# First version of a pre-norm GNN layer in raw engine blocks: table build, gathered edge messages with a segmented running max, cross-partition carry repair and node update

A Trainium2 kernel in raw Bass, reviewed for correctness before it was run.

## The reference

~~~python
import numpy as np
import jax
import jax.numpy as jnp
def _softmax(x, axis=-1):
    return jax.nn.softmax(x, axis=axis)
def _gelu(x):
    return jax.nn.gelu(x, approximate=True)
def _silu(x):
    return jax.nn.silu(x)
def _sigmoid(x):
    return jax.nn.sigmoid(x)
def _layernorm(x, axis=-1, eps=1e-05):
    m = jnp.mean(x, axis=axis, keepdims=True)
    v = jnp.var(x, axis=axis, keepdims=True)
    return (x - m) / jnp.sqrt(v + eps)
def _scatter_add(tgt, idx, src, axis=0):
    return tgt.at[idx].add(src)
def _segment_sum(src, seg, n):
    return jax.ops.segment_sum(src, seg, n)
kernel_name = 'mk_gnn_preln_d1_gnn_r8_6dfd7c'
def setup_inputs(seed: int=0):
    np.random.seed(seed)
    _w = jnp.asarray
    def _rec_inputs():
        import jax
        import jax.numpy as jnp
        _gk = jax.random.key(seed)
        x = -0.000202 + 1 * jax.random.normal(jax.random.fold_in(_gk, 1), (6250, 128), jnp.float32)
        _s = jax.random.randint(jax.random.fold_in(_gk, 2), (50000,), 0, 6250, jnp.int32)
        _d = jax.random.randint(jax.random.fold_in(_gk, 3), (50000,), 0, 6250, jnp.int32)
        _loop = jnp.arange(6250, dtype=jnp.int32)
        src = jnp.concatenate([_s, _d, _loop])
        dst = jnp.concatenate([_d, _s, _loop])
        _o = jnp.argsort(dst, stable=True)
        src = src[_o]
        dst = dst[_o]
        edge_weight = jax.random.uniform(jax.random.fold_in(_gk, 12), (106250,), jnp.float32, 0.0, 1)
        return (x, src, dst, edge_weight)
    x, src, dst, edge_weight = _rec_inputs()
    def _L0_gnn_setup():
        import jax, jax.numpy as jnp
        import numpy as np
        N_NODES = 6250
        N_EDGES = 100000
        HID = 128
        key = jax.random.key(seed)
        ks = jax.random.split(key, 10)
        s_msg = 1.0 / np.sqrt(2 * HID + 1)
        s_u1 = 1.0 / np.sqrt(2 * HID)
        s_u2 = 1.0 / np.sqrt(HID)
        return {'z': jax.random.normal(ks[0], (N_NODES, HID), dtype=jnp.float32), 'edge_weight': jax.random.uniform(ks[1], (N_EDGES,), dtype=jnp.float32), 'edge_src': jax.random.randint(ks[2], (N_EDGES,), 0, N_NODES), 'edge_dst': jax.random.randint(ks[3], (N_EDGES,), 0, N_NODES), 'Wm': jax.random.normal(ks[4], (2 * HID + 1, HID), dtype=jnp.float32) * s_msg, 'bm': jax.random.normal(ks[5], (HID,), dtype=jnp.float32) * s_msg, 'W1': jax.random.normal(ks[6], (2 * HID, HID), dtype=jnp.float32) * s_u1, 'b1': jax.random.normal(ks[7], (HID,), dtype=jnp.float32) * s_u1, 'W2': jax.random.normal(ks[8], (HID, HID), dtype=jnp.float32) * s_u2, 'b2': jax.random.normal(ks[9], (HID,), dtype=jnp.float32) * s_u2}
    _L0_gnn_all = _L0_gnn_setup()
    _L0_gnn_in = {k: v for k, v in _L0_gnn_all.items() if k in ('Wm', 'bm', 'W1', 'b1', 'W2', 'b2')}
    del _L0_gnn_all
    return {'x': x, 'src': src, 'dst': dst, 'edge_weight': edge_weight, 'L0_gnn_Wm': _L0_gnn_in['Wm'], 'L0_gnn_bm': _L0_gnn_in['bm'], 'L0_gnn_W1': _L0_gnn_in['W1'], 'L0_gnn_b1': _L0_gnn_in['b1'], 'L0_gnn_W2': _L0_gnn_in['W2'], 'L0_gnn_b2': _L0_gnn_in['b2']}
def reference(x, src, dst, edge_weight, L0_gnn_Wm, L0_gnn_bm, L0_gnn_W1, L0_gnn_b1, L0_gnn_W2, L0_gnn_b2):
    import jax
    import jax.numpy as jnp
    def _L0_gnn_ref(z, edge_weight, edge_src, edge_dst, Wm, bm, W1, b1, W2, b2):
        import jax, jax.numpy as jnp
        import numpy as np
        N_NODES = 6250
        N_EDGES = 100000
        HID = 128
        n, H = z.shape
        Wd, Ws, ww = (Wm[:H], Wm[H:2 * H], Wm[2 * H])
        msgs = z[edge_dst] @ Wd + z[edge_src] @ Ws + edge_weight[:, None] * ww[None, :] + bm
        agg = jax.ops.segment_max(msgs, edge_dst, num_segments=n)
        deg = jax.ops.segment_sum(jnp.ones_like(edge_weight), edge_dst, num_segments=n)
        agg = jnp.where(deg[:, None] > 0, agg, jnp.zeros((), dtype=z.dtype))
        W1a, W1b = (W1[:H], W1[H:])
        hidden = jax.nn.relu(z @ W1a + agg @ W1b + b1)
        return hidden @ W2 + b2
    h = jnp.maximum(_layernorm(x, axis=-1), 0.0)
    x = x + _L0_gnn_ref(h, edge_weight, src, dst, L0_gnn_Wm, L0_gnn_bm, L0_gnn_W1, L0_gnn_b1, L0_gnn_W2, L0_gnn_b2)
    return x
_drawn_inputs = setup_inputs
def setup_inputs(seed=0):
    import zlib
    import numpy as np
    out = dict(_drawn_inputs(seed))
    spreads = {}
    factors = {'edge_weight': 7.744}
    for name, (base, spread) in spreads.items():
        noise = np.random.default_rng([zlib.crc32(name.encode()), seed]).standard_normal(out[name].shape)
        drawn = base * np.exp(spread * noise) if base else spread * noise
        out[name] = jnp.asarray(drawn.astype(out[name].dtype))
    for name, factor in factors.items():
        out[name] = (out[name] * factor).astype(out[name].dtype)
    return out
~~~

## The kernel

A first version; none has passed the check yet.

The kernel normalises the nodes, builds q = h·Ws as a DRAM table and keeps p = h·Wd in SBUF. It then gathers q for each edge and takes a running maximum down every partition's sorted edges, restarting at each new destination. The last edge of each node is found by counting row heads and then entries within one row. A node whose edges cross a partition boundary receives its carry through a one-hot matmul. A four-tile pipeline then does the two-layer update and the residual, with every order between engines given by hand-placed semaphores.

~~~python
from contextlib import ExitStack
import concourse.bass as bass
from concourse import mybir
F32 = mybir.dt.float32
I32 = mybir.dt.int32
ALU = mybir.AluOpType
ACT = mybir.ActivationFunctionType
P = 128
D = 128
N_NODES = 6250
N_EDGES = 106250
NT = -(-N_NODES // P)
NN = P * NT
G = 8
SLOTS = 4
PER_LOOP = G * SLOTS
CH = -(-N_EDGES // (P * PER_LOOP)) * PER_LOOP
NE = P * CH
LOOPS = CH // PER_LOOP
ROW = 256
HEADS = NE // ROW
SB_ = 5
NS = NT + 1
NSB = NS // SB_
TG = 7
NTG = NT // TG
UG = 4
NUG = -(-NT // UG)
LAST_UG = NT - (NUG - 1) * UG
LIMIT = 3.4028234663852886e38
HUGE = 2.0 ** 127
EPS = 1e-5
OPS = 2 * G
assert NT % TG == 0 and NE % ROW == 0 and NS % (2 * SB_) == 0 and NTG % 2 == 1 and NUG % 2 == 1
def build(nc, x, src, dst, ew, Wm, bm, W1, b1, W2, b2, q_tab, m_tab, out):
    ctx = ExitStack()
    with ctx:
        def sb(name, shape, dt=F32):
            return ctx.enter_context(nc.sbuf_tensor(name, shape, dt))
        def sem(name):
            return ctx.enter_context(nc.semaphore(name))
        xs = sb("xs", [P, NT, D])
        hT = sb("hT", [P, NT * P])
        pm = sb("pm", [P, NT, D])
        rows = sb("rows", [P, NS, ROW], I32)
        src_sb = sb("src_sb", [P, CH], I32)
        dst_sb = sb("dst_sb", [P, CH], I32)
        w_sb = sb("w_sb", [P, CH])
        keep = sb("keep", [P, CH])
        gath = sb("gath", [P, SLOTS, G, D])
        runm = sb("runm", [P, SLOTS, G, D])
        xn = gath[:, 0:2, 0:TG, :]
        hring = runm[:, 0:2, 0:TG, :].rearrange("p s t f -> p s (t f)")
        q_sb = runm[:, 2, 0:TG, :]
        ident = sb("ident", [P, P])
        wsd = sb("wsd", [P, 2 * D])
        w1a = sb("w1a", [P, D])
        w1b = sb("w1b", [P, D])
        w2 = sb("w2", [P, D])
        ww_b = sb("ww_b", [P, D])
        b2_b = sb("b2_b", [P, D])
        bm_b = sb("bm_b", [P, D])
        b1_col = sb("b1_col", [P, 1])
        ones = sb("ones", [P, ROW])
        minus_huge = sb("minus_huge", [1, 1])
        head_row = sb("head_row", [1, HEADS], I32)
        head_f = sb("head_f", [1, HEADS])
        heads = sb("heads", [P, HEADS])
        node_id = sb("node_id", [P, NS])
        tile_step = sb("tile_step", [P, P])
        minus_t = sb("minus_t", [P, NT])
        junk = sb("junk", [P, 2, HEADS])
        cnt = sb("cnt", [P, NS])
        cnt2 = sb("cnt2", [P, NS])
        row_f = sb("row_f", [P, NS])
        row_i = sb("row_i", [P, NS], I32)
        row_idx = sb("row_idx", [P, 2, SB_], I32)
        src_idx = sb("src_idx", [P, 2, PER_LOOP // 2], I32)
        last_idx = sb("last_idx", [P, 2, UG], I32)
        last_f = sb("last_f", [P, NS])
        last_i = sb("last_i", [P, NS], I32)
        has = sb("has", [P, NT])
        stats = sb("stats", [P, NT, 6])
        mv = sb("mv", [P, NT, 2])
        std = sb("std", [P, NT])
        rstd = sb("rstd", [P, NT])
        eps_col = sb("eps_col", [P, 1])
        ends = sb("ends", [P, 4], I32)
        ends_f = sb("ends_f", [P, 4])
        flag = sb("flag", [P, 4])
        key_t = sb("key_t", [P, NT])
        cmask = sb("cmask", [P, P])
        cmask_T = sb("cmask_T", [P, P])
        ct = sb("ct", [P, P + 1])
        cprev = sb("cprev", [P, D])
        huge_col = sb("huge_col", [P, 1])
        spare = rows[:, :, :].rearrange("p s r -> p (s r)").bitcast(F32)
        spare = spare[:, 0:8 * UG * D].rearrange("p (n j f) -> p n j f", n=8, f=D)
        onehot = spare[:, 0, :, :]
        mmax = spare[:, 1, :, :]
        agg = spare[:, 2:4, :, :]
        aggT = spare[:, 4:6, :, :].rearrange("p s j f -> p s (j f)")
        hidT = spare[:, 6:8, :, :].rearrange("p s j f -> p s (j f)")
        ps = ctx.enter_context(nc.psum_tensor("ps", [P, 8, 512], F32))
        ps_xT = [ps[:, 2 * i:2 * i + 2, :].rearrange("p b c -> p (b c)") for i in range(2)]
        ps_qp = ps[:, 4:8, :].rearrange("p b c -> p (b c)").rearrange("p (t c) -> p t c", c=2 * D)
        ps_heads = ps[:, 0, 0:HEADS]
        ps_cmask = ps[:, 1, 0:P]
        ps_F = ps[:, 2, 0:P]
        ps_C = ps[:, 3, 0:P]
        ps_fix = ps[:, 0, :].rearrange("p (j f) -> p j f", f=D)
        ps_neg = ps[:, 1, 0:UG]
        ps_aggT = [ps[:, 2 + i, :] for i in range(2)]
        ps_hid = [ps[:, 4 + i, :] for i in range(2)]
        ps_out = [ps[:, 6 + i, :].rearrange("p (j f) -> p j f", f=D) for i in range(2)]
        const_made = sem("const_made")
        ident_zero = sem("ident_zero")
        ends_clear = sem("ends_clear")
        head_in = sem("head_in")
        x_in = sem("x_in")
        weights_in = sem("weights_in")
        edges_in = sem("edges_in")
        ends_in = sem("ends_in")
        heads_cast = sem("heads_cast")
        heads_spread = sem("heads_spread")
        counted = sem("counted")
        row_ready = sem("row_ready")
        row_idx_made = sem("row_idx_made")
        rows_in = [sem(f"rows_in{i}") for i in range(2)]
        src_idx_made = [sem(f"src_idx_made{i}") for i in range(2)]
        last_idx_made = sem("last_idx_made")
        std_made = sem("std_made")
        normed = sem("normed")
        xT_made = sem("xT_made")
        h_made = sem("h_made")
        h_kept = [sem(f"h_kept{i}") for i in range(2)]
        qp_made = sem("qp_made")
        q_taken = sem("q_taken")
        p_taken = sem("p_taken")
        q_stored = sem("q_stored")
        edge_step = sem("edge_step")
        gathered = [sem(f"gathered{i}") for i in range(SLOTS)]
        m_stored = [sem(f"m_stored{i}") for i in range(SLOTS)]
        cmask_spread = sem("cmask_spread")
        F_turned = sem("F_turned")
        carry_step = sem("carry_step")
        C_turned = sem("C_turned")
        carry_ready = sem("carry_ready")
        onehot_made = sem("onehot_made")
        fix_made = sem("fix_made")
        m_gathered = [[sem(f"m_gathered{s}_{j}") for j in range(UG)] for s in range(2)]
        joined = sem("joined")
        agg_made = sem("agg_made")
        aggT_made = sem("aggT_made")
        aggT_kept = sem("aggT_kept")
        hid_made = sem("hid_made")
        hid_kept = sem("hid_kept")
        out_made = sem("out_made")
        res_made = sem("res_made")
        res_stored = sem("res_stored")
        block = ctx.enter_context(nc.Block())
        stat_step = sem("stat_step")
        mv_step = sem("mv_step")
        rstd_made = sem("rstd_made")
        prep = sem("prep")
        cmask_made = sem("cmask_made")
        last_made = sem("last_made")
        m_rows = m_tab.rearrange("(p j) f -> p j f", p=P)
        q_rows = q_tab.rearrange("(p t) f -> p t f", p=P)
        out_rows = out.rearrange("(p t) f -> p t f", p=P)
        CONSTS = 11
        WEIGHTS = 9
        def over_tiles(row):
            return row[:, :].rearrange("p (t f) -> p t f", t=1).broadcast_to([P, NT, D])
        @block.sync
        def _(sp):
            with nc.allow_non_contiguous_dma(reason="one entry of each row"):
                sp.dma_start(head_row[:, :], dst.rearrange("(a r) -> a r", r=ROW)[:, 0:1].rearrange(
                    "a r -> r a")).then_inc(head_in, 16)
            sp.dma_start(xs[:, :, :], x.rearrange("(p t) f -> p t f", p=P)).then_inc(x_in, 16)
            sp.dma_start(src_sb[:, :], src.rearrange("(p j) -> p j", p=P)).then_inc(edges_in, 16)
            sp.dma_start(dst_sb[:, :], dst.rearrange("(p j) -> p j", p=P)).then_inc(edges_in, 16)
            sp.dma_start(w_sb[:, :], ew.rearrange("(p j) -> p j", p=P)).then_inc(edges_in, 16)
            def table_group(g, slot):
                sp.wait_ge(h_made, g + 1)
                sp.dma_start(hT[:, bass.ds(g * (TG * P), TG * P)], hring[:, slot, :]).then_inc(h_kept[slot], 16)
                sp.wait_ge(q_taken, g + 1)
                sp.dma_start(q_rows[:, bass.ds(g * TG, TG), :], q_sb[:, :, :]).then_inc(q_stored, 16)
            with sp.Fori(0, NTG // 2) as i:
                table_group(2 * i, 0)
                table_group(2 * i + 1, 1)
            table_group(NTG - 1, 0)
            with sp.Fori(0, LOOPS) as i:
                for s in range(SLOTS):
                    sp.wait_ge(edge_step, i * (OPS * SLOTS) + OPS * (s + 1))
                    sp.dma_start(m_rows[:, bass.ds(i * PER_LOOP + s * G, G), :],
                                 runm[:, s, :, :]).then_inc(m_stored[s], 16)
            def update_group(g, n):
                sp.wait_ge(res_made, g + 1)
                sp.dma_start(out_rows[:, bass.ds(g * UG, n), :],
                             xs[:, bass.ds(g * UG, n), :]).then_inc(res_stored, 16)
            with sp.Fori(0, NUG - 1) as g:
                update_group(g, UG)
            update_group(NUG - 1, LAST_UG)
            sp.wait_ge(res_stored, 16 * NUG)
        @block.gpsimd
        def _(pool):
            pool.iota(node_id[:, :], [[1, NS]], base=-1, channel_multiplier=NT,
                      allow_small_or_imprecise_dtypes=True).then_inc(const_made, 1)
            pool.memset(ones[:, :], 1.0).then_inc(const_made, 1)
            pool.memset(ends[:, :], -1).then_inc(ends_clear, 1)
            pool.memset(eps_col[:, :], EPS).then_inc(const_made, 1)
            pool.memset(ident[:, :], 0.0).then_inc(ident_zero, 1)
            pool.wait_ge(ident_zero, 1)
            pool.affine_select(out=ident[:, :], in_=ident[:, :], compare_op=ALU.not_equal, fill=1.0, base=0,
                               pattern=[[-1, P]], channel_multiplier=1).then_inc(const_made, 1)
            pool.iota(tile_step[:, :], [[NT, P]], base=0, channel_multiplier=0,
                      allow_small_or_imprecise_dtypes=True).then_inc(const_made, 1)
            pool.iota(minus_t[:, :], [[-1, NT]], base=0, channel_multiplier=0,
                      allow_small_or_imprecise_dtypes=True).then_inc(const_made, 1)
            pool.memset(minus_huge[:, :], -HUGE).then_inc(const_made, 1)
            pool.memset(keep[:, 0:1], -LIMIT).then_inc(const_made, 1)
            pool.memset(runm[:, SLOTS - 1, G - 1, :], 0.0).then_inc(const_made, 1)
            pool.memset(ct[:, 0:1], 0.0).then_inc(const_made, 1)
            pool.memset(huge_col[:, :], HUGE).then_inc(const_made, 1)
            dst_rows = dst.rearrange("(a r) -> a r", r=ROW)
            with pool.Fori(0, NSB // 2) as i:
                for slot in range(2):
                    b = 2 * i + slot
                    pool.wait_ge(row_ready, b + 1)
                    pool.wait_ge(rows_in[slot], 16 * SB_ * i)
                    pool.tensor_copy(row_idx[:, slot, :], row_i[:, bass.ds(b * SB_, SB_)]).then_inc(row_idx_made, 1)
                    pool.wait_ge(row_idx_made, b + 1)
                    for j in range(SB_):
                        pool.indirect_dma_start(
                            rows[:, bass.ds(b * SB_ + j, 1), :].rearrange("p a r -> p (a r)"), None, dst_rows,
                            bass.IndirectOffsetOnAxis(row_idx[:, slot, j:j + 1], 0)).then_inc(rows_in[slot], 16)
            pool.wait_ge(q_stored, 16 * NTG)
            def gather_group(i, s):
                pool.wait_ge(src_idx_made[s // 2], i + 1)
                for j in range(G):
                    pool.indirect_dma_start(gath[:, s, j, :], None, q_tab,
                                            bass.IndirectOffsetOnAxis(
                                                src_idx[:, s // 2, s % 2 * G + j:s % 2 * G + j + 1], 0)
                                            ).then_inc(gathered[s], 16)
            for s in range(SLOTS):
                gather_group(0, s)
            with pool.Fori(1, LOOPS) as i:
                for s in range(SLOTS):
                    pool.wait_ge(edge_step, (i - 1) * (OPS * SLOTS) + OPS * (s + 1))
                    gather_group(i, s)
            for s in range(SLOTS):
                pool.wait_ge(m_stored[s], 16 * LOOPS)
            pool.wait_ge(last_made, 1)
            pool.wait_ge(edge_step, OPS * SLOTS * LOOPS)
            def update_group(g, slot, n, wait):
                if wait:
                    pool.wait_ge(joined, (g - 1) * UG)
                pool.tensor_copy(last_idx[:, slot, 0:n], last_i[:, bass.ds(g * UG + 1, n)]).then_inc(last_idx_made, 1)
                pool.wait_ge(last_idx_made, g + 1)
                for j in range(n):
                    pool.indirect_dma_start(gath[:, slot, j, :], None, m_tab,
                                            bass.IndirectOffsetOnAxis(last_idx[:, slot, j:j + 1], 0)
                                            ).then_inc(m_gathered[slot][j], 16)
            update_group(0, 0, UG, False)
            update_group(1, 1, UG, False)
            with pool.Fori(1, NUG // 2) as i:
                update_group(2 * i, 0, UG, True)
                update_group(2 * i + 1, 1, UG, True)
            update_group(NUG - 1, 0, LAST_UG, True)
        @block.scalar
        def _(act):
            act.dma_start(wsd[:, 0:D], Wm[D:2 * D, :]).then_inc(weights_in, 16)
            act.dma_start(wsd[:, D:2 * D], Wm[0:D, :]).then_inc(weights_in, 16)
            act.dma_start(w1a[:, :], W1[0:D, :]).then_inc(weights_in, 16)
            act.dma_start(w1b[:, :], W1[D:2 * D, :]).then_inc(weights_in, 16)
            act.dma_start(w2[:, :], W2).then_inc(weights_in, 16)
            act.dma_start(ww_b[:, :], Wm[2 * D:2 * D + 1, :].broadcast_to([P, D])).then_inc(weights_in, 16)
            act.dma_start(b2_b[:, :], b2.rearrange("(a f) -> a f", a=1).broadcast_to([P, D])).then_inc(weights_in, 16)
            act.dma_start(bm_b[:, :], bm.rearrange("(a f) -> a f", a=1).broadcast_to([P, D])).then_inc(weights_in, 16)
            with nc.allow_non_contiguous_dma(reason="a bias for each partition"):
                act.dma_start(b1_col[:, :], b1.rearrange("(f a) -> f a", a=1)).then_inc(weights_in, 16)
            act.wait_ge(ends_clear, 1)
            dst_pj = dst.rearrange("(p j) -> p j", p=P)
            with nc.allow_non_contiguous_dma(reason="one entry of each partition's edges"):
                act.dma_start(ends[:, 0:1], dst_pj[:, 0:1]).then_inc(ends_in, 16)
                act.dma_start(ends[:, 1:2], dst_pj[:, CH - 1:CH]).then_inc(ends_in, 16)
                act.dma_start(ends[1:P, 2:3], dst_pj[0:P - 1, CH - 1:CH]).then_inc(ends_in, 16)
                act.dma_start(ends[0:P - 1, 3:4], dst_pj[1:P, 0:1]).then_inc(ends_in, 16)
            act.wait_ge(const_made, CONSTS)
            act.wait_ge(mv_step, NT)
            nc.scalar.activation(std[:, :], mv[:, :, 1], ACT.Sqrt, bias=eps_col[:, 0:1]).then_inc(std_made, 1)
            def table_group(i, slot):
                g = 2 * i + slot
                act.wait_ge(xT_made, g + 1)
                act.wait_ge(h_kept[slot], 16 * i)
                act.wait_ge(qp_made, g)
                nc.scalar.activation(hring[:, slot, :], ps_xT[slot][:, 0:TG * P], ACT.Relu).then_inc(h_made, 1)
                act.wait_ge(qp_made, g + 1)
                act.wait_ge(q_stored, g * 16)
                nc.scalar.copy(q_sb[:, :, :], ps_qp[:, 0:TG, 0:D]).then_inc(q_taken, 1)
                nc.scalar.copy(pm[:, bass.ds(g * TG, TG), :], ps_qp[:, 0:TG, D:2 * D]).then_inc(p_taken, 1)
            with act.Fori(0, NTG // 2) as i:
                table_group(i, 0)
                table_group(i, 1)
            table_group(NTG // 2, 0)
            act.wait_ge(edges_in, 48)
            with act.Fori(0, LOOPS) as i:
                for half in range(2):
                    act.wait_ge(gathered[2 * half], 16 * G * i)
                    act.wait_ge(gathered[2 * half + 1], 16 * G * i)
                    nc.scalar.copy(src_idx[:, half, :],
                                   src_sb[:, bass.ds(i * PER_LOOP + half * (PER_LOOP // 2), PER_LOOP // 2)]
                                   ).then_inc(src_idx_made[half], 1)
            def update_group(g, slot, n, wait):
                act.wait_ge(aggT_made, g + 1)
                if wait:
                    act.wait_ge(hid_made, g - 1)
                nc.scalar.copy(aggT[:, slot, 0:n * P], ps_aggT[slot][:, 0:n * P]).then_inc(aggT_kept, 1)
                act.wait_ge(hid_made, g + 1)
                if wait:
                    act.wait_ge(out_made, g - 1)
                nc.scalar.activation(hidT[:, slot, 0:n * P], ps_hid[slot][:, 0:n * P], ACT.Relu,
                                     bias=b1_col[:, 0:1]).then_inc(hid_kept, 1)
            update_group(0, 0, UG, False)
            update_group(1, 1, UG, False)
            with act.Fori(1, NUG // 2) as i:
                update_group(2 * i, 0, UG, True)
                update_group(2 * i + 1, 1, UG, True)
            update_group(NUG - 1, 0, LAST_UG, True)
        @block.vector
        def _(dve):
            dve.wait_ge(head_in, 16)
            nc.vector.tensor_copy(head_f[:, :], head_row[:, :]).then_inc(heads_cast, 1)
            dve.wait_ge(heads_spread, 1)
            nc.vector.tensor_copy(heads[:, :], ps_heads).then_inc(counted, 1)
            dve.wait_ge(counted, 1)
            dve.wait_ge(const_made, CONSTS)
            with dve.Fori(0, NSB) as b:
                for j in range(SB_):
                    s = b * SB_ + j
                    nc.vector.tensor_scalar(junk[:, j % 2, :], heads[:, :], node_id[:, bass.ds(s, 1)], None,
                                            ALU.is_le, ALU.add, accum_out=cnt[:, bass.ds(s, 1)]
                                            ).then_inc(counted, 1)
                dve.wait_ge(counted, (b + 1) * SB_ + 1)
                nc.vector.tensor_scalar(row_i[:, bass.ds(b * SB_, SB_)], cnt[:, bass.ds(b * SB_, SB_)], -1.0, 0.0,
                                        ALU.add, ALU.max).then_inc(row_ready, 1)
            nc.vector.tensor_scalar(row_f[:, :], cnt[:, :], -1.0, 0.0, ALU.add, ALU.max).then_inc(counted, 1)
            dve.wait_ge(x_in, 16)
            with dve.Fori(0, NT // TG) as g:
                for j in range(TG):
                    nc.vector.bn_stats(stats[:, bass.ds(g * TG + j, 1), :].rearrange("p a c -> p (a c)"),
                                       xs[:, bass.ds(g * TG + j, 1), :].rearrange("p a f -> p (a f)")
                                       ).then_inc(stat_step, 1)
                dve.wait_ge(stat_step, (g + 1) * TG)
                for j in range(TG):
                    nc.vector.bn_aggr(mv[:, bass.ds(g * TG + j, 1), :].rearrange("p a c -> p (a c)"),
                                      stats[:, bass.ds(g * TG + j, 1), :].rearrange("p a c -> p (a c)")
                                      ).then_inc(mv_step, 1)
            dve.wait_ge(std_made, 1)
            nc.vector.reciprocal(rstd[:, :], std[:, :]).then_inc(rstd_made, 1)
            dve.wait_ge(rstd_made, 1)
            def norm_group(g, slot, wait):
                if wait:
                    dve.wait_ge(xT_made, g - 1)
                for j in range(TG):
                    t = g * TG + j
                    nc.vector.tensor_scalar(xn[:, slot, j, :], xs[:, bass.ds(t, 1), :].rearrange("p a f -> p (a f)"),
                                            mv[:, bass.ds(t, 1), 0:1].rearrange("p a c -> p (a c)"),
                                            rstd[:, bass.ds(t, 1)], ALU.subtract, ALU.mult).then_inc(normed, 1)
            norm_group(0, 0, False)
            norm_group(1, 1, False)
            with dve.Fori(1, NTG // 2) as i:
                norm_group(2 * i, 0, True)
                norm_group(2 * i + 1, 1, True)
            norm_group(NTG - 1, 0, True)
            dve.wait_ge(weights_in, 16 * WEIGHTS)
            dve.wait_ge(normed, NT)
            nc.vector.tensor_tensor(xs[:, :, :], xs[:, :, :], over_tiles(b2_b), ALU.add).then_inc(prep, 1)
            dve.wait_ge(edges_in, 48)
            nc.vector.tensor_tensor(keep[:, 1:CH], dst_sb[:, 1:CH], dst_sb[:, 0:CH - 1],
                                    ALU.is_equal).then_inc(prep, 1)
            dve.wait_ge(ends_in, 64)
            nc.vector.tensor_copy(ends_f[:, :], ends[:, :]).then_inc(prep, 1)
            dve.wait_ge(prep, 2)
            nc.vector.tensor_scalar(keep[:, 1:CH], keep[:, 1:CH], 2.0, -1.0, ALU.mult, ALU.add).then_inc(prep, 1)
            dve.wait_ge(prep, 3)
            nc.vector.tensor_tensor(flag[:, 0:1], ends_f[:, 1:2], ends_f[:, 2:3], ALU.is_equal).then_inc(prep, 1)
            nc.vector.tensor_tensor(flag[:, 1:2], ends_f[:, 0:1], ends_f[:, 2:3], ALU.is_equal).then_inc(prep, 1)
            nc.vector.tensor_tensor(flag[:, 2:3], ends_f[:, 0:1], ends_f[:, 3:4], ALU.not_equal).then_inc(prep, 1)
            dve.wait_ge(prep, 4)
            nc.vector.tensor_scalar(keep[:, 1:CH], keep[:, 1:CH], LIMIT, None, ALU.mult).then_inc(prep, 1)
            dve.wait_ge(prep, 7)
            nc.vector.tensor_tensor(flag[:, 1:2], flag[:, 1:2], flag[:, 2:3], ALU.mult).then_inc(prep, 1)
            nc.vector.tensor_scalar(flag[:, 0:1], flag[:, 0:1], 2.0, -1.0, ALU.mult, ALU.add).then_inc(prep, 1)
            dve.wait_ge(prep, 9)
            nc.vector.scalar_tensor_tensor(out=flag[:, 3:4], in0=ends_f[:, 0:1], scalar=1.0, in1=flag[:, 1:2],
                                           op0=ALU.add, op1=ALU.mult).then_inc(prep, 1)
            dve.wait_ge(prep, 10)
            nc.vector.tensor_scalar(cmask[:, :], ones[:, 0:P], flag[:, 0:1], LIMIT, ALU.mult,
                                    ALU.mult).then_inc(cmask_made, 1)
            dve.wait_ge(prep, 11)
            nc.vector.tensor_scalar(key_t[:, :], minus_t[:, :], flag[:, 3:4], -1.0, ALU.add,
                                    ALU.add).then_inc(prep, 1)
            with dve.Fori(0, NSB // 2) as i:
                for slot in range(2):
                    dve.wait_ge(rows_in[slot], 16 * SB_ * (i + 1))
                    for j in range(SB_):
                        c = (2 * i + slot) * SB_ + j
                        nc.vector.scalar_tensor_tensor(
                            out=junk[:, j % 2, 0:ROW], in0=rows[:, bass.ds(c, 1), :].rearrange("p a r -> p (a r)"),
                            scalar=node_id[:, bass.ds(c, 1)], in1=ones[:, :], op0=ALU.is_le, op1=ALU.mult,
                            accum_out=cnt2[:, bass.ds(c, 1)]).then_inc(counted, 1)
            dve.wait_ge(counted, 2 * NS + 2)
            nc.vector.scalar_tensor_tensor(out=last_f[:, :], in0=row_f[:, :], scalar=float(ROW), in1=cnt2[:, :],
                                           op0=ALU.mult, op1=ALU.add).then_inc(prep, 1)
            dve.wait_ge(prep, 13)
            nc.vector.tensor_tensor(has[:, :], last_f[:, 1:NS], last_f[:, 0:NT], ALU.is_gt).then_inc(prep, 1)
            nc.vector.tensor_scalar(last_i[:, :], last_f[:, :], -1.0, 0.0, ALU.add, ALU.max).then_inc(last_made, 1)
            dve.wait_ge(p_taken, NTG)
            nc.vector.tensor_tensor(pm[:, :, :], pm[:, :, :], over_tiles(bm_b), ALU.add).then_inc(prep, 1)
            dve.wait_ge(prep, 15)
            nc.vector.tensor_tensor(pm[:, :, :], pm[:, :, :],
                                    has[:, :].rearrange("p (t a) -> p t a", a=1).broadcast_to([P, NT, D]),
                                    ALU.mult).then_inc(prep, 1)
            dve.wait_ge(h_kept[0], 16 * (NTG - NTG // 2))
            dve.wait_ge(h_kept[1], 16 * (NTG // 2))
            with dve.Fori(0, LOOPS) as i:
                for s in range(SLOTS):
                    base = i * (OPS * SLOTS) + OPS * s
                    def message(j):
                        nc.vector.scalar_tensor_tensor(
                            out=gath[:, s, j, :], in0=ww_b[:, :], scalar=w_sb[:, bass.ds(i * PER_LOOP + s * G + j, 1)],
                            in1=gath[:, s, j, :], op0=ALU.mult, op1=ALU.add).then_inc(edge_step, 1)
                    def maximum(j):
                        before = runm[:, s, j - 1, :] if j else runm[:, (s - 1) % SLOTS, G - 1, :]
                        dve.wait_ge(edge_step, base + (2 * j + 1))
                        nc.vector.scalar_tensor_tensor(
                            out=runm[:, s, j, :], in0=before, scalar=keep[:, bass.ds(i * PER_LOOP + s * G + j, 1)],
                            in1=gath[:, s, j, :], op0=ALU.min, op1=ALU.max).then_inc(edge_step, 1)
                    dve.wait_ge(gathered[s], 16 * G * (i + 1))
                    dve.wait_ge(m_stored[s], 16 * i)
                    message(0)
                    for j in range(1, G):
                        message(j)
                        maximum(j - 1)
                    maximum(G - 1)
            def onehots(g, n):
                for j in range(n):
                    nc.vector.tensor_scalar(onehot[:, j, :], tile_step[:, :], key_t[:, bass.ds(g * UG + j, 1)], None,
                                            ALU.is_equal).then_inc(onehot_made, 1)
            dve.wait_ge(cmask_spread, 1)
            nc.vector.tensor_copy(cmask_T[:, :], ps_cmask).then_inc(carry_step, 1)
            dve.wait_ge(carry_step, 1)
            dve.wait_ge(F_turned, 1)
            nc.vector.tensor_tensor_scan(ct[:, 1:P + 1], cmask_T[:, :], ps_F, 0.0, ALU.min,
                                         ALU.max).then_inc(carry_step, 1)
            dve.wait_ge(prep, 16)
            onehots(0, UG)
            dve.wait_ge(C_turned, 1)
            nc.vector.tensor_copy(cprev[:, :], ps_C).then_inc(carry_ready, 1)
            def finish_group(g, slot, n):
                dve.wait_ge(out_made, g + 1)
                nc.vector.tensor_tensor(xs[:, bass.ds(g * UG, n), :], ps_out[slot][:, 0:n, :],
                                        xs[:, bass.ds(g * UG, n), :], ALU.add).then_inc(res_made, 1)
            def update_group(g, i, slot, n, n_next, first):
                dve.wait_ge(fix_made, g + 1)
                for j in range(n):
                    dve.wait_ge(m_gathered[slot][j], 16 * (i + 1))
                    nc.vector.scalar_tensor_tensor(out=mmax[:, j, :], in0=ps_fix[:, j, :], scalar=ps_neg[:, j:j + 1],
                                                   in1=gath[:, slot, j, :], op0=ALU.add, op1=ALU.max
                                                   ).then_inc(joined, 1)
                if not first:
                    dve.wait_ge(aggT_made, g - 1)
                for j in range(n):
                    t = g * UG + j
                    dve.wait_ge(joined, t + 1)
                    nc.vector.scalar_tensor_tensor(out=agg[:, slot, j, :], in0=mmax[:, j, :],
                                                   scalar=has[:, bass.ds(t, 1)],
                                                   in1=pm[:, bass.ds(t, 1), :].rearrange("p a f -> p (a f)"),
                                                   op0=ALU.mult, op1=ALU.add).then_inc(agg_made, 1)
                if n_next:
                    onehots(g + 1, n_next)
                if not first:
                    finish_group(g - 1, 1 - slot, UG)
            update_group(0, 0, 0, UG, UG, True)
            with dve.Fori(0, (NUG - 3) // 2) as i:
                update_group(2 * i + 1, i, 1, UG, UG, False)
                update_group(2 * i + 2, i + 1, 0, UG, UG, False)
            update_group(NUG - 2, (NUG - 3) // 2, 1, UG, LAST_UG, False)
            update_group(NUG - 1, (NUG - 1) // 2, 0, LAST_UG, 0, False)
            finish_group(NUG - 1, 0, LAST_UG)
        @block.tensor
        def _(pe):
            pe.wait_ge(heads_cast, 1)
            pe.wait_ge(const_made, CONSTS)
            nc.tensor.matmul(ps_heads, ones[0:1, 0:P], head_f[:, :], start=True, stop=True).then_inc(heads_spread, 1)
            pe.wait_ge(weights_in, 16 * WEIGHTS)
            pe.wait_ge(counted, 1)
            def table_group(g, slot, wait):
                for j in range(TG):
                    pe.wait_ge(normed, g * TG + j + 1)
                    last = nc.tensor.transpose(ps_xT[slot][:, j * P:(j + 1) * P], xn[:, slot, j, :], ident[:, :])
                last.then_inc(xT_made, 1)
                pe.wait_ge(h_made, g + 1)
                pe.wait_ge(p_taken, g)
                for j in range(TG):
                    last = nc.tensor.matmul(ps_qp[:, j, :], hring[:, slot, j * P:(j + 1) * P], wsd[:, :],
                                            start=True, stop=True)
                last.then_inc(qp_made, 1)
            with pe.Fori(0, NTG // 2) as i:
                table_group(2 * i, 0, True)
                table_group(2 * i + 1, 1, True)
            table_group(NTG - 1, 0, True)
            pe.wait_ge(cmask_made, 1)
            nc.tensor.transpose(ps_cmask, cmask[:, :], ident[:, :]).then_inc(cmask_spread, 1)
            pe.wait_ge(edge_step, OPS * SLOTS * LOOPS)
            nc.tensor.transpose(ps_F, runm[:, SLOTS - 1, G - 1, :], ident[:, :]).then_inc(F_turned, 1)
            pe.wait_ge(carry_step, 2)
            nc.tensor.transpose(ps_C, ct[:, 0:P], ident[:, :]).then_inc(C_turned, 1)
            pe.wait_ge(carry_ready, 1)
            def carries(g, n):
                pe.wait_ge(onehot_made, g * UG + n)
                pe.wait_ge(joined, g * UG)
                for j in range(n):
                    nc.tensor.matmul(ps_fix[:, j, :], onehot[:, j, :], cprev[:, :], start=True, stop=True)
                    nc.tensor.matmul(ps_neg[:, j:j + 1], onehot[:, j, :], huge_col[:, :], start=True, stop=False)
                    last = nc.tensor.matmul(ps_neg[:, j:j + 1], ones[0:1, 0:P], minus_huge[:, :],
                                            start=False, stop=True)
                last.then_inc(fix_made, 1)
            def update_group(g, slot, n, n_next, wait):
                pe.wait_ge(agg_made, g * UG + n)
                if wait:
                    pe.wait_ge(aggT_kept, g - 1)
                for j in range(n):
                    last = nc.tensor.transpose(ps_aggT[slot][:, j * P:(j + 1) * P], agg[:, slot, j, :], ident[:, :])
                last.then_inc(aggT_made, 1)
                if wait:
                    pe.wait_ge(hid_kept, g - 1)
                nc.tensor.matmul(ps_hid[slot][:, 0:n * P], w1a[:, :], hT[:, bass.ds(g * (UG * P), n * P)],
                                 start=True, stop=False)
                pe.wait_ge(aggT_kept, g + 1)
                nc.tensor.matmul(ps_hid[slot][:, 0:n * P], w1b[:, :], aggT[:, slot, 0:n * P],
                                 start=False, stop=True).then_inc(hid_made, 1)
                if n_next:
                    carries(g + 1, n_next)
                pe.wait_ge(hid_kept, g + 1)
                if wait:
                    pe.wait_ge(res_made, g - 1)
                for j in range(n):
                    last = nc.tensor.matmul(ps_out[slot][:, j, :], hidT[:, slot, j * P:(j + 1) * P], w2[:, :],
                                            start=True, stop=True)
                last.then_inc(out_made, 1)
            carries(0, UG)
            pe.wait_ge(h_kept[0], 16 * (NTG - NTG // 2))
            pe.wait_ge(h_kept[1], 16 * (NTG // 2))
            update_group(0, 0, UG, UG, False)
            with pe.Fori(0, (NUG - 3) // 2) as i:
                update_group(2 * i + 1, 1, UG, UG, True)
                update_group(2 * i + 2, 0, UG, UG, True)
            update_group(NUG - 2, 1, UG, LAST_UG, True)
            update_group(NUG - 1, 0, LAST_UG, 0, True)
_INS = ['x', 'src', 'dst', 'edge_weight', 'L0_gnn_Wm', 'L0_gnn_bm', 'L0_gnn_W1', 'L0_gnn_b1', 'L0_gnn_W2', 'L0_gnn_b2']
def kernel(**inputs):
    import numpy as _np
    import concourse.bacc as _bacc
    from concourse import mybir as _mybir
    from concourse.bass_utils import run_bass_kernel_spmd as _run
    nc = _bacc.Bacc("TRN2", target_bir_lowering=False, num_devices=1)
    pads = {'x': (NN, 0), 'src': (NE, 0), 'dst': (NE, N_NODES), 'edge_weight': (NE, 0)}
    arrays, args = {}, []
    for name in _INS:
        a = _np.ascontiguousarray(inputs[name])
        if name in pads:
            n, value = pads[name]
            padded = _np.full((n,) + a.shape[1:], value, a.dtype)
            padded[:len(a)] = a
            a = padded
        arrays[f"in_{name}_dram"] = a
        args.append(nc.dram_tensor(f"in_{name}_dram", a.shape, _mybir.dt.from_np(a.dtype), kind="ExternalInput").ap())
    q_tab = nc.dram_tensor("q_tab", (NN, D), _mybir.dt.float32, kind="Internal").ap()
    m_tab = nc.dram_tensor("m_tab", (NE, D), _mybir.dt.float32, kind="Internal").ap()
    out = nc.dram_tensor("out_0_dram", (NN, D), _mybir.dt.float32, kind="ExternalOutput").ap()
    build(nc, *args, q_tab, m_tab, out)
    r = _run(nc, [arrays], core_ids=[0])
    return r.results[0]["out_0_dram"][:N_NODES]
~~~

## The check

The check is the build for the chip, then a run in the instruction-level simulator with its race detector on. The run must end, and the outputs must be finite and agree with the reference within bounds. The ways it can end:

A. it passes
B. a data race: two accesses to the same memory (SBUF, PSUM or DRAM) that nothing orders, a PSUM bank conflict among them
C. a semaphore race: a wait that different increments can meet, or an increment or clear that is not ordered with a wait and can change what the wait sees
D. deadlock or hang: instructions wait on each other for ever, whether the build finds the cycle, the simulator stops, or the run times out
E. NaN or inf turns up in an output or on the way
F. wrong values: finite, but they differ from the reference by more than the check allows
G. a read of memory that was never written or still holds another tile's data, or an access out of bounds
H. the build refuses the kernel: no space, an operand or instruction that the hardware rules do not allow, or a check of the builder such as low-precision accumulation
I. the chip stops the program with an error

## The review, before the run

Sizes: NT=49, NN=6272, CH=832, NE=106496, LOOPS=26, HEADS=416, NS=50, NSB=10, NTG=7, NUG=13, LAST_UG=1. SBUF comes to about 193 KB per partition, under the usable 208 KiB. PSUM is exactly eight banks. About 67 semaphores are used.

**Counts**
- `const_made` gets 11 increments, matching `CONSTS`.
- `counted` runs 1 + 50 + 1 + 50 = 102 = `2 * NS + 2`.
- `prep` runs 1 to 16, and each wait covers the value read next.
- In the edge loop `maximum(j)` waits for `base + (2 * j + 1)`. `maximum(j-1)` is increment 2j+1 and `message(j)` is at or before it.
- `joined`, `agg_made` and `onehot_made` all end at 49. `m_gathered` follows the trip index of its own slot.

**Reused buffers**
- `gath` as `xn`: the first gathers wait for `q_stored, 16 * NTG`, which follows every transpose through `qp_made` and `q_taken`.
- `runm` as `hring` and `q_sb`: DVE waits for both `h_kept` totals. `gathered` carries the order after `q_stored`.
- `rows` as `spare`: the wait for `counted` 102 follows every read of `rows`.
- `src_idx` is rewritten only after both of its slots' gathers are complete. `last_idx` and the update's gather slots wait for `joined, (g - 1) * UG`.
- `mmax`: group g waits for `fix_made, g + 1`, which PE raises after `agg_made` of group g-1.
- `b1_col` has no direct wait on ACT, but `hid_made` follows PE's `weights_in`.

**DMA semaphores.** Each wait asks for the total of all DMAs issued up to and including the round it waits for. Pool waits for `rows_in[slot], 16 * SB_ * i` before it issues more on that slot. A later round cannot fill an earlier wait.

**PSUM.** The table phase uses banks 0-1 and 2-3 for transposes and 4-7 for q and p; PE waits for `h_made` and `p_taken`. The update phase uses 0 fix, 1 neg, 2-3 aggT, 4-5 hid, 6-7 out, each ordered by a `kept`, `joined` or `res_made` wait. The `ps_neg` groups open and close one after another. Nothing else starts in the `ps_hid` bank between its two matmuls.

**Deadlock.** `carries(g+1)` needs `onehots(g+1)`, which DVE issues before it waits in `finish_group(g-1)`. The table ring between DVE, PE, ACT and SP also advances from group 0.

**Values.** Column s of `node_id` is node 49p+s-1, so `last_f` is the inclusive edge count and `has` compares neighbours. Padded destinations of 6250 keep the order sorted. Min with ±`LIMIT` restarts or continues the maximum. `ps_neg` is exactly 0 on a hit and -2^127 otherwise. p and bm are constant within a node, so adding them after the maximum is sound. Every q and m row is written before it is gathered. Nothing overflows, provided the transpose moves `LIMIT` unchanged.

**Least trusted: `junk[:, j % 2, :]`.** It is the only same-engine conflict with no wait. In the first loop j=0 and j=2 write the same half with nothing between them but j=1. In the second loop `SB_` is odd, so j=4 and the next block's j=0 are consecutive writes to half 0. The only wait between them is `rows_in`, which does not order DVE against itself. Nothing reads `junk`, and an in-order VectorE should land these writes in order. The Trainium skill's VectorE page warns of same-engine read-after-write, not of this case. A detector that demands a semaphore for any same-engine overlap would report it.

Smaller doubts remain. Many scalar pointers and `accum_out` columns have register-held addresses, which the builder must accept. Six semaphores are entered after `nc.Block()`, so they are released before the block closes.

Chances: A 44%, B 28%, C 4%, D 4%, E 3%, F 5%, G 2%, H 9%, I 1%.

Forecast: A

## The result

The version failed with a data race.

~~~text
RaceCondition: Single-core race (core 0)
WRITE(junk) without proper synchronization with prior op WRITE(junk) which is DVE instruction #3, but this WRITE is only synchronized with DVE instructions through #2.
Prior Instruction I-831 : DVE TensorScalarPtr out=[dt.float32@junk_set:[[832, 128], [1, 416]], dt.float32@cnt_set:R[DVE_tmp_829][[50, 128], [1, 1]]] in=[dt.float32@heads_set:[[416, 128], [1, 416]], dt.float32@node_id_set:R[DVE_tmp_832][[50, 128], [1, 1]]] op0=AluOpType.is_le reverse0=False op1=AluOpType.add reverse1=False apply_transpose=False is_tensor_scalar_addr=False is_scalar_tensor_tensor=False is_tensor_tensor_scan=False negate_second_output=False  update:S[counted]++1
Current Instruction I-849 : DVE TensorScalarPtr out=[dt.float32@junk_set:[[832, 128], [1, 416]], dt.float32@cnt_set:R[DVE_tmp_847][[50, 128], [1, 1]]] in=[dt.float32@heads_set:[[416, 128], [1, 416]], dt.float32@node_id_set:R[DVE_tmp_850][[50, 128], [1, 1]]] op0=AluOpType.is_le reverse0=False op1=AluOpType.add reverse1=False apply_transpose=False is_tensor_scalar_addr=False is_scalar_tensor_tensor=False is_tensor_tensor_scan=False negate_second_output=False  update:S[counted]++1
~~~

## The repair

A later version passed the same check. Against the failing version:

~~~diff
--- before.py
+++ after.py
@@ -19,7 +19,7 @@
 LOOPS = CH // PER_LOOP
 ROW = 256
 HEADS = NE // ROW
-SB_ = 5
+SB_ = 10
 NS = NT + 1
 NSB = NS // SB_
 TG = 7
@@ -31,7 +31,7 @@
 HUGE = 2.0 ** 127
 EPS = 1e-5
 OPS = 2 * G
-assert NT % TG == 0 and NE % ROW == 0 and NS % (2 * SB_) == 0 and NTG % 2 == 1 and NUG % 2 == 1
+assert NT % TG == 0 and NE % ROW == 0 and NS % SB_ == 0 and NTG % 2 == 1 and NUG % 2 == 1
 def build(nc, x, src, dst, ew, Wm, bm, W1, b1, W2, b2, q_tab, m_tab, out):
     ctx = ExitStack()
     with ctx:
@@ -74,14 +74,15 @@
         cnt2 = sb("cnt2", [P, NS])
         row_f = sb("row_f", [P, NS])
         row_i = sb("row_i", [P, NS], I32)
-        row_idx = sb("row_idx", [P, 2, SB_], I32)
         src_idx = sb("src_idx", [P, 2, PER_LOOP // 2], I32)
         last_idx = sb("last_idx", [P, 2, UG], I32)
         last_f = sb("last_f", [P, NS])
         last_i = sb("last_i", [P, NS], I32)
         has = sb("has", [P, NT])
         stats = sb("stats", [P, NT, 6])
-        mv = sb("mv", [P, NT, 2])
+        mean = sb("mean", [P, NT])
+        diff = sb("diff", [P, NT])
+        var = sb("var", [P, NT])
         std = sb("std", [P, NT])
         rstd = sb("rstd", [P, NT])
         eps_col = sb("eps_col", [P, 1])
@@ -125,8 +126,7 @@
         heads_spread = sem("heads_spread")
         counted = sem("counted")
         row_ready = sem("row_ready")
-        row_idx_made = sem("row_idx_made")
-        rows_in = [sem(f"rows_in{i}") for i in range(2)]
+        rows_in = [sem(f"rows_in{i}") for i in range(NSB)]
         src_idx_made = [sem(f"src_idx_made{i}") for i in range(2)]
         last_idx_made = sem("last_idx_made")
         std_made = sem("std_made")
@@ -160,7 +160,7 @@
         res_stored = sem("res_stored")
         block = ctx.enter_context(nc.Block())
         stat_step = sem("stat_step")
-        mv_step = sem("mv_step")
+        var_made = sem("var_made")
         rstd_made = sem("rstd_made")
         prep = sem("prep")
         cmask_made = sem("cmask_made")
@@ -224,20 +224,15 @@
             pool.memset(ct[:, 0:1], 0.0).then_inc(const_made, 1)
             pool.memset(huge_col[:, :], HUGE).then_inc(const_made, 1)
             dst_rows = dst.rearrange("(a r) -> a r", r=ROW)
-            with pool.Fori(0, NSB // 2) as i:
-                for slot in range(2):
-                    b = 2 * i + slot
-                    pool.wait_ge(row_ready, b + 1)
-                    pool.wait_ge(rows_in[slot], 16 * SB_ * i)
-                    pool.tensor_copy(row_idx[:, slot, :], row_i[:, bass.ds(b * SB_, SB_)]).then_inc(row_idx_made, 1)
-                    pool.wait_ge(row_idx_made, b + 1)
-                    for j in range(SB_):
-                        pool.indirect_dma_start(
-                            rows[:, bass.ds(b * SB_ + j, 1), :].rearrange("p a r -> p (a r)"), None, dst_rows,
-                            bass.IndirectOffsetOnAxis(row_idx[:, slot, j:j + 1], 0)).then_inc(rows_in[slot], 16)
+            for b in range(NSB):
+                pool.wait_ge(row_ready, b + 1)
+                for s in range(b * SB_, (b + 1) * SB_):
+                    pool.indirect_dma_start(rows[:, s, :], None, dst_rows,
+                                            bass.IndirectOffsetOnAxis(row_i[:, s:s + 1], 0)).then_inc(rows_in[b], 16)
             pool.wait_ge(q_stored, 16 * NTG)
             def gather_group(i, s):
                 pool.wait_ge(src_idx_made[s // 2], i + 1)
+                pool.nop(nofuse=True)
                 for j in range(G):
                     pool.indirect_dma_start(gath[:, s, j, :], None, q_tab,
                                             bass.IndirectOffsetOnAxis(
@@ -248,6 +243,7 @@
             with pool.Fori(1, LOOPS) as i:
                 for s in range(SLOTS):
                     pool.wait_ge(edge_step, (i - 1) * (OPS * SLOTS) + OPS * (s + 1))
+                    pool.nop(nofuse=True)
                     gather_group(i, s)
             for s in range(SLOTS):
                 pool.wait_ge(m_stored[s], 16 * LOOPS)
@@ -258,6 +254,7 @@
                     pool.wait_ge(joined, (g - 1) * UG)
                 pool.tensor_copy(last_idx[:, slot, 0:n], last_i[:, bass.ds(g * UG + 1, n)]).then_inc(last_idx_made, 1)
                 pool.wait_ge(last_idx_made, g + 1)
+                pool.nop(nofuse=True)
                 for j in range(n):
                     pool.indirect_dma_start(gath[:, slot, j, :], None, m_tab,
                                             bass.IndirectOffsetOnAxis(last_idx[:, slot, j:j + 1], 0)
@@ -288,8 +285,8 @@
                 act.dma_start(ends[1:P, 2:3], dst_pj[0:P - 1, CH - 1:CH]).then_inc(ends_in, 16)
                 act.dma_start(ends[0:P - 1, 3:4], dst_pj[1:P, 0:1]).then_inc(ends_in, 16)
             act.wait_ge(const_made, CONSTS)
-            act.wait_ge(mv_step, NT)
-            nc.scalar.activation(std[:, :], mv[:, :, 1], ACT.Sqrt, bias=eps_col[:, 0:1]).then_inc(std_made, 1)
+            act.wait_ge(var_made, 1)
+            nc.scalar.activation(std[:, :], var[:, :], ACT.Sqrt, bias=eps_col[:, 0:1]).then_inc(std_made, 1)
             def table_group(i, slot):
                 g = 2 * i + slot
                 act.wait_ge(xT_made, g + 1)
@@ -339,6 +336,7 @@
             with dve.Fori(0, NSB) as b:
                 for j in range(SB_):
                     s = b * SB_ + j
+                    dve.wait_ge(counted, s)
                     nc.vector.tensor_scalar(junk[:, j % 2, :], heads[:, :], node_id[:, bass.ds(s, 1)], None,
                                             ALU.is_le, ALU.add, accum_out=cnt[:, bass.ds(s, 1)]
                                             ).then_inc(counted, 1)
@@ -352,11 +350,17 @@
                     nc.vector.bn_stats(stats[:, bass.ds(g * TG + j, 1), :].rearrange("p a c -> p (a c)"),
                                        xs[:, bass.ds(g * TG + j, 1), :].rearrange("p a f -> p (a f)")
                                        ).then_inc(stat_step, 1)
-                dve.wait_ge(stat_step, (g + 1) * TG)
-                for j in range(TG):
-                    nc.vector.bn_aggr(mv[:, bass.ds(g * TG + j, 1), :].rearrange("p a c -> p (a c)"),
-                                      stats[:, bass.ds(g * TG + j, 1), :].rearrange("p a c -> p (a c)")
-                                      ).then_inc(mv_step, 1)
+            dve.wait_ge(stat_step, NT)
+            nc.vector.tensor_tensor(mean[:, :], stats[:, :, 1], stats[:, :, 4], ALU.add).then_inc(stat_step, 1)
+            nc.vector.tensor_tensor(diff[:, :], stats[:, :, 1], stats[:, :, 4], ALU.subtract).then_inc(stat_step, 1)
+            nc.vector.tensor_tensor(var[:, :], stats[:, :, 2], stats[:, :, 5], ALU.add).then_inc(stat_step, 1)
+            dve.wait_ge(stat_step, NT + 2)
+            nc.vector.scalar_tensor_tensor(out=diff[:, :], in0=diff[:, :], scalar=0.25, in1=diff[:, :],
+                                           op0=ALU.mult, op1=ALU.mult).then_inc(stat_step, 1)
+            nc.vector.tensor_scalar(mean[:, :], mean[:, :], 0.5, None, ALU.mult).then_inc(stat_step, 1)
+            dve.wait_ge(stat_step, NT + 4)
+            nc.vector.scalar_tensor_tensor(out=var[:, :], in0=var[:, :], scalar=1.0 / D, in1=diff[:, :],
+                                           op0=ALU.mult, op1=ALU.add).then_inc(var_made, 1)
             dve.wait_ge(std_made, 1)
             nc.vector.reciprocal(rstd[:, :], std[:, :]).then_inc(rstd_made, 1)
             dve.wait_ge(rstd_made, 1)
@@ -366,7 +370,7 @@
                 for j in range(TG):
                     t = g * TG + j
                     nc.vector.tensor_scalar(xn[:, slot, j, :], xs[:, bass.ds(t, 1), :].rearrange("p a f -> p (a f)"),
-                                            mv[:, bass.ds(t, 1), 0:1].rearrange("p a c -> p (a c)"),
+                                            mean[:, bass.ds(t, 1)],
                                             rstd[:, bass.ds(t, 1)], ALU.subtract, ALU.mult).then_inc(normed, 1)
             norm_group(0, 0, False)
             norm_group(1, 1, False)
@@ -402,13 +406,14 @@
             dve.wait_ge(prep, 11)
             nc.vector.tensor_scalar(key_t[:, :], minus_t[:, :], flag[:, 3:4], -1.0, ALU.add,
                                     ALU.add).then_inc(prep, 1)
-            with dve.Fori(0, NSB // 2) as i:
-                for slot in range(2):
-                    dve.wait_ge(rows_in[slot], 16 * SB_ * (i + 1))
-                    for j in range(SB_):
-                        c = (2 * i + slot) * SB_ + j
+            for b in range(NSB):
+                dve.wait_ge(rows_in[b], 16 * SB_)
+                with dve.Fori(0, SB_ // 2) as i:
+                    for j in range(2):
+                        c = i * 2 + (b * SB_ + j)
+                        dve.wait_ge(counted, c + (NS + 1))
                         nc.vector.scalar_tensor_tensor(
-                            out=junk[:, j % 2, 0:ROW], in0=rows[:, bass.ds(c, 1), :].rearrange("p a r -> p (a r)"),
+                            out=junk[:, j, 0:ROW], in0=rows[:, bass.ds(c, 1), :].rearrange("p a r -> p (a r)"),
                             scalar=node_id[:, bass.ds(c, 1)], in1=ones[:, :], op0=ALU.is_le, op1=ALU.mult,
                             accum_out=cnt2[:, bass.ds(c, 1)]).then_inc(counted, 1)
             dve.wait_ge(counted, 2 * NS + 2)
~~~

## Which parts matter

Each of these was run through the same check:

- only the part of the repair at lines 22 to 34 (from `SB_ = 5`) of the failing version: failed with a data race, as before
- only the part of the repair at lines 241 to 261 (from `for j in range(G):`) of the failing version: failed with a data race, as before
- the repair without its part at lines 22 to 34 (from `SB_ = 5`) of the failing version: deadlocked ("DeadlockException: Deadlock detected! / simulate(): machine quiescent with 9 timeline(s) still parked — deadlock: /   core 0 I-2629: parked on DeviceAcquire { device: Engine { engine: PE, component: WAIT_STAGE }, role: OTHER, parts: DeviceParts { mask: 65535, mode: 0 } }")
- the repair without its part at lines 241 to 261 (from `for j in range(G):`) of the failing version: passed the check

## Why

**The fault.** `junk` is a scratch output with two halves, and nothing ever reads it. The first counting loop writes it five times per trip:

`nc.vector.tensor_scalar(junk[:, j % 2, :], heads[:, :], node_id[:, bass.ds(s, 1)], None,`

For j=0, 2 and 4 the half is the same, and the loop has no wait between the instructions. Its only wait, `dve.wait_ge(counted, (b + 1) * SB_ + 1)`, stands after all five.

**How the message arises.** The first DVE datapath instruction is the copy into `head_f`. The second is the copy into `heads`, which raises `counted` to 1. `dve.wait_ge(counted, 1)` covers that second one, so the engine is "only synchronized with DVE instructions through #2". Instruction #3 is j=0 of the first trip, which writes half 0. The next writer of half 0 is j=2, and it reaches the engine with no later wait on #3's increment. The tool prints two `TensorScalarPtr` writes of `junk` that both update `counted`. That the current one is j=2 follows from this count, since the print shows no loop index. Later trips are safe from earlier ones: after the first trip DVE waits for `counted` 6, which covers s=4.

The second loop, over `rows`, has the same pattern. Because `SB_` is 5, j=4 of one block and j=0 of the next also fall in one half. No run shows that loop reported.

**What removes it.** The line that answers the message is `dve.wait_ge(counted, s)`. Column s leaves `counted` at s+2, so reaching s means column s-2, the previous writer of that half, has completed. Its twin in the second loop is `dve.wait_ge(counted, c + (NS + 1))`. There `counted` starts at 52 and column c leaves it at 53+c, so 51+c again means column c-2 has completed. Both waits are real completion orders and do not hide the overlap from the check. No run tries them alone.

**`SB_ = 10`.** Alone it still fails with a data race, as it must: j=0 and j=2 still share a half without a wait. It is needed only by the repair's new second loop. `Fori(0, SB_ // 2)` with two columns per trip covers four of five columns when `SB_` is 5. `counted` then stands at 52+8=60 after two blocks. Column c=10 waits for 61, and DVE itself would have to supply that increment. The run without this part deadlocked, which fits. The printed line shows only an instruction parked on PE and does not name the DVE wait. An even `SB_` also makes the parity of c agree with the half across blocks.

**What has no part in it.** The three `pool.nop(nofuse=True)` lines do not matter: the repair passes without them, and alone they still race.

**Not settled.** No run isolates the replacement of `bn_aggr` by explicit mean and variance, the removal of `row_idx`, or the change to one `rows_in` semaphore per block. None of them touches `junk`, so none is needed for this message. Whether any of them cures a second fault is not shown.

## On a chip

Probably only the checker objects. In the code nothing reads `junk`, so neither write order could change an output, and the counts travel through `cnt`. The Trainium skill's page "VectorE: DVE Perf Modes" measures stale same-engine read-after-write but reports no write-after-write case; no chip run is shown.

## The review in hindsight

The review found the exact place and pair, "In the first loop j=0 and j=2 write the same half with nothing between them but j=1", and even wrote that "A detector that demands a semaphore for any same-engine overlap would report it." It then forecast A with B at 28%.

The step that went wrong is "Nothing reads `junk`, and an in-order VectorE should land these writes in order." That answers whether values could be harmed. The check asks whether a semaphore orders the two accesses. The forecast of A leans, without support, on the detector taking program order on one engine as an order for two writes, although the review had named the other possibility.

The code held evidence against that. `dve.wait_ge(normed, NT)` stands before the in-place add to `xs`. `normed` is raised only by DVE, and that wait does nothing but order DVE's own write after DVE's own reads. The kernel thus spends a semaphore wait on a same-engine overlap that is no read-after-write, while `junk` has none. Setting the last value waited for (`counted` 1) against the increment of j=0 (`counted` 2) gives the tool's message directly.

## What to carry to other kernels

In hand-synchronised code, treat two writes by one engine other than TensorE to the same bytes as needing a completion wait or an explicit drain between them, even for a scratch output that nothing reads. For each rotating buffer, find the previous writer of the slot and check that the last semaphore value waited for covers that writer's increment. Work this out inside one trip and across the trip boundary, where an odd trip length breaks a two-slot alternation. When a loop is rewritten in pairs, check that the count divides, since a lost column also loses its increment.
